# Pooled gated attention with normalisation, then an upsampled selective state-space scan

A Trainium2 kernel in raw Bass, and a series of changes to it. Each change is traced through the code, then its result is given.

In `attention_phase`, `pool` pools each of eight images into `xv` and `xh`, `act` scales them into `tg`, and `pe`, `dve` and `act` form keys, queries and values in eight chunks of 512 tokens before a softmax attention whose row maxima come from a separate score pass. The normalised tokens go through DRAM as `zn` to `mamba_phase`. There the five queues handle tiles of 512 upsampled positions: `step` advances 16 states by a scan, while `prep` readies a later tile and `post` finishes an earlier one, both spread over the indices `n` below `K`. Each queue runs its own instruction list in order. Within a phase, a handover of a buffer between queues rests on semaphore counts that reach the consumer directly or through the waits of other queues.

## The inputs

The reference program's inputs, by name, type and shape:

~~~text
x: float32 [8, 64, 128, 128]
L0_conv_Wq: float32 [64, 64]
L0_conv_bq: float32 [64]
L0_conv_Wk: float32 [64, 64]
L0_conv_bk: float32 [64]
L0_conv_dw0: float32 [64, 1, 5, 1]
L0_conv_bdw0: float32 [64]
L0_conv_pw0: float32 [64, 64]
L0_conv_bpw0: float32 [64]
L0_conv_g0: float32 [64]
L0_conv_be0: float32 [64]
L0_conv_dw1: float32 [64, 1, 1, 5]
L0_conv_bdw1: float32 [64]
L0_conv_pw1: float32 [64, 64]
L0_conv_bpw1: float32 [64]
L0_conv_g1: float32 [64]
L0_conv_be1: float32 [64]
L0_conv_Wh: float32 [64, 128]
L0_conv_bh: float32 [64]
L0_conv_Wo: float32 [64, 64]
L0_conv_bo: float32 [64]
L0_conv_Wp: float32 [64, 64]
L0_conv_bp: float32 [64]
L0_conv_gn: float32 [64]
L0_conv_bn_: float32 [64]
L1_conv_in_proj_w: float32 [256, 64]
L1_conv_conv_w: float32 [128, 4]
L1_conv_conv_b: float32 [128]
L1_conv_x_proj_w: float32 [36, 128]
L1_conv_dt_proj_w: float32 [128, 4]
L1_conv_dt_proj_b: float32 [128]
L1_conv_A_log: float32 [128, 16]
L1_conv_D: float32 [128]
L1_conv_out_proj_w: float32 [64, 128]
L1_conv_proj_w: float32 [64, 64]
L1_conv_proj_b: float32 [64]
L1_conv_ln_g: float32 [64]
L1_conv_ln_b: float32 [64]
~~~

## The kernel

This version passes the check below. Parts that the changes do not touch are left out, as marked.

~~~python
from contextlib import ExitStack
import numpy as np
import concourse.bass as bass
from concourse import mybir
F32 = mybir.dt.float32
BF16 = mybir.dt.bfloat16
ALU = mybir.AluOpType
ACT = mybir.ActivationFunctionType
AX = mybir.AxisListType
LN_EXP = "natural_log_exp_and_others"
P = 128
B, C, H, W = 8, 64, 128, 128
HP, WP = H // 2, W // 2
N = HP * WP
TB = 512
NQ = N // TB
KT = N // P
MAX_ROW_T = 20
PADH = HP + 4
D = 128
S = 16
TAPS = 4
EPS = 1e-5
INV_STD = float(1.0 / np.sqrt(1.0 + 1e-5))
TILES = B * H * W // TB
TPI = TILES // B
PAIRS = TPI // 2
HEAD = 64
TAIL = 576
LAYOUT = [
# ... lines 31 to 44 left out
NCOL = _o
def operand(tile, name):
    o, r, c = AT[name]
    return tile[0:r, o:o + c]
def attention_phase(nc, x, small, sel, zn):
    with ExitStack() as ctx:
        def sb(name, shape, dt=F32):
            return ctx.enter_context(nc.sbuf_tensor(name, shape, dt))
        def psum(name):
            return ctx.enter_context(nc.psum_tensor(name, [P, TB], F32))
        def sem(name):
            return ctx.enter_context(nc.semaphore(name))
# ... lines 57 to 154 left out
        def _(sp):
# ... lines 156 to 161 left out
            def load_x(b, first):
                with sp.Fori(0, 4) as c2:
                    for s in range(2):
                        sp.wait_ge(pooled[s], (b * 4 + c2) * 2)
                        for h in range(2):
                            sp.dma_start(xin[s][64 * h:64 * h + 64, :, :].rearrange("p h w -> p (h w)"),
                                         x[b, :, bass.ds((c2 * 2 + s) * 2048, 2048)]).then_inc(x_in[s], 16)
            def store_zn(b):
                with sp.Fori(0, NQ // 2) as j2:
                    for s in range(2):
                        sp.wait_ge(zn_ready[s], b * (NQ // 2) + j2 + 1)
                        dst = zn[bass.ds(HEAD + b * N + (j2 * 2 + s) * TB, TB), :]
                        sp.dma_start(dst.rearrange("(q p) c -> p q c", p=P),
                                     znb[s][:, :, :]).then_inc(zn_out[s], 16)
            load_x(0, True)
            with sp.Fori(0, B - 1) as b:
                load_x(b + 1, False)
                store_zn(b)
            store_zn(B - 1)
            for s in range(2):
                sp.wait_ge(zn_out[s], 16 * B * NQ // 2)
            sp.wait_ge(pads_out, 16 * (1 + TAIL // 64))
        @block.gpsimd
        def _(pool):
            pool.memset(zeros[:, :], 0.0).then_inc(zeroed, 1)
            pool.memset(xb[:, :], 0.0).then_inc(zeroed, 1)
            pool.memset(v[:, :, C:C + 1], 1.0).then_inc(zeroed, 1)
            pool.wait_ge(zeroed, 3)
            with pool.Fori(0, B) as b:
                pool.wait_ge(tap_h, b * 5)
                pool.wait_ge(v_mm, b * NQ)
                pool.wait_ge(tg_ready, b * 2 * NQ)
                pool.wait_ge(tap_v, b * NQ * 5)
                pool.sem_inc(pool_passed, 1)
                with pool.Fori(0, 4) as c2:
                    for s in range(2):
                        c = c2 * 2 + s
                        pool.wait_ge(x_in[s], (b * 4 + c2 + 1) * 32)
                        pool.wait_ge(pooled[1 - s], (b * 4 + c2 + s) * 2)
                        pool.tensor_tensor(rowsum[:, :, :], xin[s][:, 0:16:2, :], xin[s][:, 1:16:2, :],
                                           ALU.add).then_inc(rows_added, 1)
                        pool.wait_ge(rows_added, (b * 4 + c2) * 2 + s + 1)
                        pool.tensor_tensor(xv[:, bass.ds(2 + c * 8, 8), :], rowsum[0:64, :, 0:W:2],
                                           rowsum[0:64, :, 1:W:2], ALU.add).then_inc(pooled[s], 1)
                        pool.tensor_tensor(xh[:, bass.ds(c * 8, 8), 2:2 + WP], rowsum[64:128, :, 0:W:2],
                                           rowsum[64:128, :, 1:W:2], ALU.add).then_inc(pooled[s], 1)
                yh = yc[64:128, :].rearrange("p (h w) -> p h w", w=WP)
                pool.wait_ge(pooled[0], (b + 1) * 8)
                pool.wait_ge(pooled[1], (b + 1) * 8)
                pool.wait_ge(gelu_done, b * NQ)
                pool.wait_ge(ph_mm, b * NQ)
                pool.wait_ge(setup_v, 4)
                for k in range(5):
                    tap = dwq[64:128, k:k + 1].unsqueeze(2).broadcast_to([64, HP, WP])
                    to = yh if k == 0 else yg[64:128, :].rearrange("p (h w) -> p h w", w=WP)
                    if k >= 2:
                        pool.wait_ge(tap_h, b * 5 + k)
# ... lines 219 to 223 left out
        def _(dve):
# ... lines 225 to 235 left out
            dve.wait_ge(setup_p, 2)
            dve.tensor_scalar(wc[:, :], st[0][:, 0:P], C ** -0.5, None, ALU.mult).then_inc(setup_v, 1)
            dve.tensor_scalar(bqq[:, 0:1], st[1][:, 0:1], w("bh"), C ** -0.5, ALU.add, ALU.mult).then_inc(setup_v, 1)
            def vertical(b, ch):
                yv = yc[0:64, bass.ds(ch * TB, TB)].rearrange("p (h w) -> p h w", w=WP)
                for k in range(5):
                    rows = xv[:, bass.ds(ch * 8 + k, 8), :]
                    if k == 0:
                        dve.wait_ge(gelu_done, b * NQ)
                        dve.tensor_scalar(yv, rows, dwq[0:64, 0:1], None, ALU.mult).then_inc(tap_v, 1)
                    else:
                        dve.wait_ge(tap_v, (b * NQ + ch) * 5 + k)
                        dve.scalar_tensor_tensor(yv, rows, dwq[0:64, k:k + 1], yv, ALU.mult,
                                                 ALU.add).then_inc(tap_v, 1)
            def maxima(g):
                for t in range(32):
                    dve.wait_ge(s1_mm, g * 32 + t + 1)
                    dve.tensor_reduce(mpart[:, t:t + 1], s1[t % 2][:, :], AX.X, ALU.max).then_inc(s1_max, 1)
                    if t % 8 == 7:
                        qb = t // 8
                        dve.wait_ge(s1_max, g * 32 + t + 1)
                        if t == 7:
                            dve.wait_ge(mrow_mm, g)
                        dve.tensor_reduce(mq[:, qb:qb + 1], mpart[:, t - 7:t + 1], AX.X,
                                          ALU.max).then_inc(mq_done, 1)
            def normalise(b, j2, s):
# ... lines 262 to 265 left out
                for qb in range(4):
                    vq = v[:, bass.ds((j2 * 2 + s) * 4 + qb, 1), 0:C].rearrange("p a c -> p (a c)")
                    dve.scalar_tensor_tensor(z[:, qb, :], zt[:, qb, 0:C], rden[:, qb:qb + 1], vq,
                                             ALU.mult, ALU.add).then_inc(z_step, 1)
# ... lines 270 to 272 left out
                dve.wait_ge(z_step, g * 9 + 9)
                dve.sem_inc(dve_passed, 1)
                for qb in range(4):
                    dve.bn_aggr(mv[:, qb, :], stats[:, qb, :]).then_inc(var_done, 1)
# ... lines 277 to 288 left out
            def mean(b):
                for s in range(2):
                    dve.wait_ge(pooled[s], (b + 1) * 8)
                dve.wait_ge(tg_ready, b * 2 * NQ)
                dve.tensor_reduce(gsum[0:64, :], xv[:, 2:2 + HP, :], AX.XY, ALU.add).then_inc(gap_v, 1)
                dve.wait_ge(gap_v, b * 3 + 1)
                for half in range(2):
                    dve.tensor_scalar(gapf[64 * half:64 * half + 64, :], gsum[0:64, :], 1.0 / (16 * N), None,
                                      ALU.mult).then_inc(gap_v, 1)
            def image(b, more):
                for ch in range(NQ):
                    g = b * NQ + ch
                    cols = slice(ch * TB, ch * TB + TB)
                    dve.wait_ge(sig_done, g + 1)
                    dve.wait_ge(k_mm, g + 1)
                    dve.wait_ge(kf_done, g)
                    dve.scalar_tensor_tensor(kb[:, :], s1[ch % 2][:, :], w("bk"), sg[ch % 2][:, :], ALU.add,
                                             ALU.mult).then_inc(kb_done[ch % 2], 1)
                    dve.wait_ge(kb_done[ch % 2], b * (NQ // 2) + ch // 2 + 1)
                    dve.tensor_tensor(kf[:, cols], kb[:, :], tg[:, cols], ALU.add).then_inc(kf_done, 1)
                    dve.wait_ge(v_mm, g + 1)
                    dve.tensor_tensor(v[:, ch * 4:ch * 4 + 4, 0:C],
                                      vb[:, 0:4 * C].rearrange("p (t c) -> p t c", c=C),
                                      w("bo").unsqueeze(1).broadcast_to([P, 4, C]), ALU.add).then_inc(v_done, 1)
                    if ch > 0:
                        middle(g - 1, ch - 1)
                middle(b * NQ + NQ - 1, NQ - 1)
                dve.wait_ge(ka_done, (b + 1) * NQ)
# ... lines 317 to 323 left out
                if more:
                    mean(b + 1)
                    vertical(b + 1, 0)
                with dve.Fori(0, NQ // 2 - 1) as j2:
                    for s in range(2):
                        maxima(b * NQ + j2 * 2 + s + 2)
# ... lines 330 to 336 left out
            def middle(g, ch):
                cols = slice(ch * TB, ch * TB + TB)
                dve.wait_ge(kh_done, g + 1)
                dve.tensor_tensor(ka[64:128, cols], kf[64:128, cols], ka[64:128, cols],
                                  ALU.subtract).then_inc(ka_done, 1)
            mean(0)
            with dve.Fori(0, NQ) as ch:
                vertical(0, ch)
            with dve.Fori(0, B - 1) as b:
                image(b, True)
            image(B - 1, False)
        @block.scalar
        def _(act):
            def exps(g, next_cols, rest):
                for t in range(KT):
                    if t == MAX_ROW_T and next_cols is not None:
                        max_row(g + 1, next_cols)
                    if t == KT - 6 and rest:
                        rstds(g - 1)
                    act.wait_ge(st_mm, g * KT + t + 1)
                    if t >= 3:
                        act.wait_ge(pv_mm, g * KT + t - 2)
                    act.activation(prob[t % 3][:, :], st[t % 2][:, :], ACT.Exp).then_inc(exp_done, 1)
            def max_row(g, cols):
                act.wait_ge(mrow_mm, g + 1)
                act.mul(qf[64:65, cols], rb[0:1, :], -1.0).then_inc(mrow_done, 1)
            def outputs(g):
                act.wait_ge(pv_mm, (g + 1) * KT)
                act.wait_ge(zt_mm, g)
                act.copy(osb[0:C + 1, :], ob[0:C + 1, :]).then_inc(o_done, 1)
            def rstds(g):
                act.wait_ge(var_done, g * 4 + 4)
                act.activation(lnv[:, :], mv[:, :, 1], ACT.Ln, bias=w("eps")).then_inc(setup_a, 1)
                act.wait_ge(setup_a, g + 1)
                act.activation(rstd[:, :], lnv[:, :], ACT.Exp, scale=-0.5).then_inc(rstd_done, 1)
            def keys(b, ch):
                g = b * NQ + ch
                act.wait_ge(q_mm, g + 1)
                act.wait_ge(kb_done[ch % 2], b * (NQ // 2) + ch // 2)
                act.activation(sg[ch % 2][:, :], st[ch % 2][:, :], ACT.Sigmoid, bias=w("bq")).then_inc(sig_done, 1)
                if ch > 0:
                    act.wait_ge(kf_done, g)
                    act.copy(ka[:, (ch - 1) * TB:ch * TB], kf[:, (ch - 1) * TB:ch * TB]).then_inc(kh_done, 1)
            act.wait_ge(small_in, 16)
            with act.Fori(0, B) as b:
                act.wait_ge(gap_v, b * 3 + 3)
                for ch in range(NQ):
# ... lines 384 to 386 left out
                    act.activation(tg[0:64, cols].rearrange("p (h w) -> p h w", w=WP),
                                   xv[:, 2 + ch * 8:10 + ch * 8, :], ACT.Copy,
                                   scale=gapf[0:64, :]).then_inc(tg_ready, 1)
                    act.activation(tg[64:128, cols].rearrange("p (h w) -> p h w", w=WP),
                                   xh[:, rows, 2:2 + WP], ACT.Copy, scale=gapf[64:128, :]).then_inc(tg_ready, 1)
                    if ch > 0:
                        keys(b, ch - 1)
                keys(b, NQ - 1)
                act.wait_ge(kf_done, b * NQ + NQ)
                act.copy(ka[:, N - TB:N], kf[:, N - TB:N]).then_inc(kh_done, 1)
                act.wait_ge(tap_v, (b + 1) * NQ * 5)
                act.wait_ge(tap_h, (b + 1) * 5)
                act.wait_ge(setup_v, 10)
                for ch in range(NQ + 1):
                    if ch < NQ:
                        cols = slice(ch * TB, ch * TB + TB)
                        act.activation(yg[:, cols], yc[:, cols], ACT.Gelu, bias=w("bdw")).then_inc(gelu_done, 1)
                    if ch > 0:
                        k = ch - 1
                        cols = slice(k * TB, k * TB + TB)
                        act.wait_ge(ph_mm, b * NQ + k + 1)
                        act.activation(qf[:, cols], s1[k % 2][:, :], ACT.Identity, bias=bqq[:, 0:1])\
                           .then_inc(qf_done[k % 2], 1)
                        act.wait_ge(qf_done[k % 2], b * (NQ // 2) + k // 2 + 1)
                        act.copy(qh[:, cols], qf[:, cols]).then_inc(qh_done, 1)
                act.preload_act_table_set(LN_EXP)
                act.wait_ge(qm_done, (b + 1) * NQ)
# ... lines 414 to 425 left out
        def _(pe):
# ... lines 427 to 435 left out
            def score_block(t, j):
                qb, kc = t // 8, t % 8
                q = bass.ds(j * TB + qb * P, P)
                keys = ka[:, kc * TB:kc * TB + TB]
                pe.matmul(s1[t % 2][:, :], qh[:, q], keys, start=True, stop=False)
                pe.matmul(s1[t % 2][:, :], qm[:, q], keys, start=False, stop=True).then_inc(s1_mm, 1)
            def maxima_blocks(g, j, t):
                pe.wait_ge(s1_max, g * 32 + t - 1) if t >= 2 else pe.wait_ge(s1_max, g * 32)
                score_block(t, j)
            def max_rows(g):
                pe.wait_ge(mq_done, g * 4 + 4)
                pe.wait_ge(mrow_done, g)
                for qb in range(4):
                    mm = pe.matmul(rb[0:1, qb * P:qb * P + P], mq[:, qb:qb + 1], w("ident"),
                                   start=True, stop=True)
                mm.then_inc(mrow_mm, 1)
            def project(g):
                pe.wait_ge(o_done, g + 1)
                pe.wait_ge(ln_step, g * 5)
                for qb in range(4):
                    mm = pe.matmul(zt[:, qb, :], osb[0:C + 1, qb * P:qb * P + P], w("wpX"), start=True, stop=True)
                mm.then_inc(zt_mm, 1)
            def chunk(g, j, ahead, behind):
                pe.wait_ge(mrow_done, g + 1)
                q = qf[0:C + 1, bass.ds(j * TB, TB)]
                for t in range(KT + 2):
                    if t < KT:
# ... lines 463 to 469 left out
                    if ahead and t == MAX_ROW_T - 2:
                        max_rows(g + 1)
                    if behind and t == 3:
                        project(g - 1)
                    if t >= 2:
                        k = t - 2
                        if k == 0:
                            pe.wait_ge(o_done, g)
                        pe.wait_ge(exp_done, g * KT + k + 1)
                        pe.matmul(ob[0:C + 1, :], v[:, k, :], prob[k % 3][:, :], start=(k == 0),
                                  stop=(k == KT - 1)).then_inc(pv_mm, 1)
            with pe.Fori(0, B) as b:
                for ch in range(NQ):
                    g = b * NQ + ch
                    cols = slice(ch * TB, ch * TB + TB)
                    pe.wait_ge(tg_ready, (b * NQ + ch + 1) * 2)
                    pe.wait_ge(kb_done[ch % 2], b * (NQ // 2) + ch // 2)
                    pe.sem_inc(pe_passed, 1)
                    pe.matmul(st[ch % 2][:, :], w("wqT"), tg[0:64, cols], start=True, stop=True).then_inc(q_mm, 1)
                    pe.matmul(s1[ch % 2][:, :], w("wkT"), tg[0:64, cols], start=True, stop=True).then_inc(k_mm, 1)
                    pe.wait_ge(v_done, g)
                    pe.sem_inc(pe_passed, 1)
                    for t in range(4):
                        o = 2 * WP + (ch * 4 + t) * P
                        mm = pe.matmul(vb[:, t * C:t * C + C], xb[0:64, o:o + P], woq[:, :], start=True, stop=True)
                    mm.then_inc(v_mm, 1)
                for ch in range(NQ):
                    pe.wait_ge(kb_done[ch % 2], (b + 1) * (NQ // 2))
                    pe.wait_ge(gelu_done, b * NQ + ch + 1)
                    pe.wait_ge(qf_done[ch % 2], b * (NQ // 2) + ch // 2)
                    pe.matmul(s1[ch % 2][:, :], wc[:, :], yg[:, ch * TB:ch * TB + TB], start=True,
                              stop=True).then_inc(ph_mm, 1)
                pe.wait_ge(qm_done, (b + 1) * NQ)
                pe.wait_ge(krow, b + 1)
                pe.wait_ge(v_done, (b + 1) * NQ)
                for t in range(32):
                    maxima_blocks(b * NQ, 0, t)
                max_rows(b * NQ)
                chunk(b * NQ, 0, True, False)
                with pe.Fori(1, NQ - 1) as j:
                    chunk(b * NQ + j, j, True, True)
                chunk(b * NQ + NQ - 1, NQ - 1, False, True)
                project(b * NQ + NQ - 1)
K = 14
LEAD = 4
LAG = 2
def mamba_phase(nc, zn, small, sel, out):
    with ExitStack() as ctx:
        def sb(name, shape, dt=F32):
            return ctx.enter_context(nc.sbuf_tensor(name, shape, dt))
        def psum(name):
            return ctx.enter_context(nc.psum_tensor(name, [P, TB], F32))
        def sem(name):
            return ctx.enter_context(nc.semaphore(name))
# ... lines 524 to 541 left out
        du = [sb(f"du{i}", [P, TB]) for i in range(2)]
        bcs = [sb(f"bcs{i}", [96, TB], BF16) for i in range(2)]
        rest = sb("rest", [96, TB])
        av = sb("av", [P, TB])
# ... lines 546 to 625 left out
            def load(tau, par):
                for k in range(3):
                    sp.dma_start(zw[par][:, k, :], zn[bass.ds(HEAD + tau * P + 64 * (k - 1), P), :])\
                      .then_inc(zw_in[par], 16)
# ... lines 630 to 649 left out
        def _(pool):
            def prep(n, tau, par, first):
                if n == 9:
                    pool.wait_ge(tv_done, tau + 1)
                    pool.wait_ge(dl_done, tau)
                    pool.tensor_tensor(cv[:, :], ev[:, :], tv[:, :], ALU.subtract).then_inc(cv_done, 1)
                    pool.wait_ge(cv_done, tau + 1)
                    pool.wait_ge(lv_done, tau + 1)
                    pool.tensor_tensor(l2[:, :], lv[:, :], cv[:, :], ALU.add).then_inc(l2_done, 1)
            def post(n, g, s, k):
                if n == 7:
                    residual(g, 1 - s, k)
            def residual(g, par, k):
                pool.wait_ge(so_done, g + 1)
                pool.wait_ge(ures_done, g)
                pool.wait_ge(out_dma[par], k * 16)
                pool.tensor_tensor(ot[par][:, :], so[:, :], ures[par][:, :], ALU.add).then_inc(add_done, 1)
            def step(n, g, first):
                c = g * S + n
                pool.wait_ge(scan_done, c + 1)
                pool.wait_ge(cc_done, c + 1)
                if not first or n >= 4:
                    pool.wait_ge(sum_mm, c - 3)
                pool.tensor_tensor(pr[:, n % 4, :], h[:, n, :], cc[:, n % 8, :], ALU.mult).then_inc(prod_done, 1)
            for n in range(K):
                prep(n, 0, 0, True)
            for n in range(K):
                step(n, 0, True)
                prep(n, 1, 1, True)
            with pool.Fori(0, B) as b:
                with pool.Fori(0, PAIRS) as i:
                    for s in range(2):
                        g = b * TPI + i * 2 + s
# ... lines 683 to 690 left out
        def _(dve):
# ... lines 692 to 705 left out
            def row_weights(tau, par, k, m):
                dve.wait_ge(zw_in[par], (k + 1) * 48)
                dve.wait_ge(u_mm, tau)
                for r in range(2):
                    dve.tensor_tensor(zr[:, 2 * r:2 * r + 2, :, :],
                                      zw[par][:, r:r + 2, :].unsqueeze(2).broadcast_to([P, 2, 2, C]),
                                      rowW[:, m, 2 * r:2 * r + 2].unsqueeze(2).unsqueeze(3)
                                      .broadcast_to([P, 2, 2, C]), ALU.mult).then_inc(zr_done, 1)
            def prep(n, tau, par, k, m, first):
                if n == 1:
                    if first and tau == 0:
                        dve.memset(u2[0][0:64, 0:2], 0.0).then_inc(hist_done, 1)
                        dve.memset(u2[0][64:128, 0:3], 0.0).then_inc(hist_done, 1)
                    else:
                        dve.wait_ge(u2_done, tau * 2)
                        if not first:
                            dve.wait_ge(conv_mm, tau - 1)
                        dve.tensor_copy(u2[par][0:64, 0:2], u2[1 - par][0:64, TB:TB + 2]).then_inc(hist_done, 1)
                        dve.tensor_copy(u2[par][64:128, 0:3], u2[1 - par][64:128, TB:TB + 3])\
                            .then_inc(hist_done, 1)
                if n == 8:
                    dve.wait_ge(hi_done, tau + 1)
                    dve.tensor_tensor(rest[0:64, :], ubank[0:64, :], bcs[par][0:64, :], ALU.subtract)\
                       .then_inc(rest_done, 1)
                    dve.wait_ge(ev_done, tau + 1)
                    dve.wait_ge(cv_done, tau)
                    dve.tensor_scalar(tv[:, :], ev[:, :], 1.0, -1.0, ALU.add, ALU.add).then_inc(tv_done, 1)
                if n == 10:
                    dve.wait_ge(mid_done, tau + 1)
                    dve.tensor_tensor(bcs[par][32:64, :], rest[32:64, :], bcs[par][32:64, :], ALU.subtract)\
                       .then_inc(bcs_done, 1)
                if n == 11:
                    dve.wait_ge(rv_done, tau + 1)
                    dve.wait_ge(l2_done, tau + 1)
                    if not first:
                        dve.wait_ge(da_done, (tau - 1) * S)
                    dve.tensor_tensor(dl[par][:, :], l2[:, :], rv[:, :], ALU.add).then_inc(dl_done, 1)
                    dve.wait_ge(dl_done, tau + 1)
                    dve.wait_ge(xc_done, tau + 1)
                    dve.tensor_tensor(du[par][:, :], dl[par][:, :], xc[par][:, :], ALU.mult).then_inc(du_done, 1)
                if n == 13:
                    row_weights(tau + 1, 1 - par, k + par, m + 1)
            def post(n, g, s):
                if n == 0:
                    dve.wait_ge(u2_done, g * 2 + 2)
                    dve.wait_ge(add_done, g)
                    dve.tensor_copy(ures[s][:, :], u2[s][0:64, 2:2 + TB]).then_inc(ures_done, 1)
                if n == 2:
                    dve.wait_ge(sum_mm, (g + 1) * S)
                    dve.scalar_tensor_tensor(ya[:, :], xc[s][:, :], w("Dv"), ybank[:, :], ALU.mult,
                                             ALU.add).then_inc(ya_done, 1)
                    dve.wait_ge(ya_done, g + 1)
                    dve.wait_ge(pc_mm, g)
                    dve.tensor_tensor(yb[:, :], ya[:, :], sz[s][:, :], ALU.mult).then_inc(yb_done, 1)
                if n == 12:
                    dve.wait_ge(rs_done, g + 1)
                    dve.wait_ge(so_done, g + 1)
                    dve.scalar_tensor_tensor(qn[:, :], pbank[0:64, :], pbc[:, :], rs[:, :], ALU.add,
                                             ALU.mult).then_inc(qn_done, 1)
            def inputs(n, g, par, first):
                if not first or n >= 4:
                    dve.wait_ge(scan_done, g * S + n - 3)
                dve.wait_ge(bb_mm, g * S + n + 1)
                if n == 0:
                    dve.wait_ge(du_done, g + 1)
                dve.tensor_tensor(db[:, n % 4, :], bbank[n % 2][:, :], du[par][:, :], ALU.mult)\
                   .then_inc(db_done, 1)
            def step(n, g, par, first, fresh):
                c = g * S + n
                if n < S - 1:
                    inputs(n + 1, g, par, fresh)
                else:
                    inputs(0, g + 1, 1 - par, False)
                dve.wait_ge(db_done, c + 1)
                dve.wait_ge(da_done, c + 1)
                if not first:
                    dve.wait_ge(prod_done, c - S + 1)
                dve.tensor_tensor_scan(h[:, n, :], da[:, n % 8, :], db[:, n % 4, :], h[:, n, TB - 1:TB],
                                       ALU.mult, ALU.add).then_inc(scan_done, 1)
# ... lines 785 to 788 left out
            for n in range(K):
                step(n, 0, 0, True, True)
                prep(n, 1, 1, 0, 1, True)
            with dve.Fori(0, B) as b:
                with dve.Fori(0, PAIRS) as i:
                    for s in range(2):
                        g = b * TPI + i * 2 + s
                        for n in range(K, S):
                            step(n, g, s, True, False)
                        for n in range(K):
                            step(n, g + 1, 1 - s, False, False)
                            post(n, g, s)
                            prep(n, g + 2, s, b * PAIRS + i + 1, i * 2 + s + 2, False)
        @block.scalar
        def _(act):
            act.wait_ge(small_in, 32)
            act.preload_act_table_set(LN_EXP)
            act.activation(aexp[:, :], w("Alog"), ACT.Exp).then_inc(ini_a, 1)
            act.wait_ge(ini_v, 10)
            def prep(n, tau, par, first):
                if n == 2:
                    act.wait_ge(u_mm, tau + 1)
                    if not first:
                        act.wait_ge(ures_done, tau - 1)
                    if not first:
                        act.wait_ge(hist_done, tau * 2)
                    act.copy(u2[par][0:64, 2:2 + TB], ubank[0:64, :]).then_inc(u2_done, 1)
                    act.copy(u2[par][64:128, 3:3 + TB], ubank[64:128, :]).then_inc(u2_done, 1)
                if n == 4:
                    act.wait_ge(conv_mm, tau + 1)
                    if not first:
                        act.wait_ge(ya_done, tau - 1)
                    act.activation(xc[par][:, :], vbank[:, :], ACT.Silu, bias=w("convb")).then_inc(xc_done, 1)
                    act.wait_ge(z_mm, tau + 1)
                    if not first:
                        act.wait_ge(yb_done, tau - 1)
                    act.activation(sz[par][:, :], ubank[:, :], ACT.Silu).then_inc(sz_done, 1)
                    if not first:
                        finish(tau - 2)
                    act.preload_act_table_set(LN_EXP)
                if n == 7:
                    act.wait_ge(v_mm, tau + 1)
                    act.activation(av[:, :], vbank[:, :], ACT.Abs, bias=w("dtb")).then_inc(abs_done, 1)
                    act.wait_ge(bc_mm, tau + 1)
                    if not first:
                        act.wait_ge(cc_mm, (tau - 1) * S)
                    act.copy(bcs[par][:, :], ubank[0:96, :]).then_inc(hi_done, 1)
                    act.wait_ge(abs_done, tau + 1)
                    act.wait_ge(l2_done, tau)
                    act.activation(ev[:, :], av[:, :], ACT.Exp, scale=-1.0).then_inc(ev_done, 1)
                    act.wait_ge(ev_done, tau + 1)
                    act.activation(lv[:, :], ev[:, :], ACT.Ln, bias=1.0).then_inc(lv_done, 1)
                if n == 9:
                    act.wait_ge(dl_done, tau)
                    act.activation(rv[:, :], vbank[:, :], ACT.Relu, bias=w("dtb")).then_inc(rv_done, 1)
                    act.wait_ge(rest_done, tau + 1)
                    act.copy(bcs[par][0:64, :], rest[0:64, :]).then_inc(mid_done, 1)
            def finish(g):
                act.wait_ge(qn_done, g)
                act.wait_ge(add_done, g)
                act.activation(so[:, :], qn[:, :], ACT.Silu, bias=w("lnb"), scale=w("lng")).then_inc(so_done, 1)
            def post(n, g, s):
                if n == 6:
                    act.wait_ge(pc_mm, g + 1)
                    act.wait_ge(var_mm, g)
                    act.activation(sq[:, :], pbank[0:64, :], ACT.Square, bias=pbc[:, :]).then_inc(sq_done, 1)
                if n == 10:
                    act.wait_ge(var_mm, g + 1)
                    act.activation(lnr[64:128, :], pbank[64:128, :], ACT.Ln, bias=w("eps")[64:128, :])\
                       .then_inc(lnr_done, 1)
                    act.wait_ge(lnr_done, g + 1)
                    act.wait_ge(qn_done, g)
                    act.activation(rs[:, :], lnr[64:128, :], ACT.Exp, scale=-0.5).then_inc(rs_done, 1)
            def decay(n, g, par, first):
                c = g * S + n
                if n == 0:
                    act.wait_ge(dl_done, g + 1)
                if not first or n >= 8:
                    act.wait_ge(scan_done, c - 7)
                act.activation(da[:, n % 8, :], dl[par][:, :], ACT.Exp, scale=a[:, n:n + 1]).then_inc(da_done, 1)
            def copy_c(n, g, first):
                c = g * S + n
                act.wait_ge(cc_mm, c + 1)
                if not first or n >= 8:
                    act.wait_ge(prod_done, c - 7)
                act.copy(cc[:, n % 8, :], cbank[n % 2][:, :]).then_inc(cc_done, 1)
            def step(n, g, par, first):
                if n + LEAD < S:
                    copy_c(n + LEAD, g, first)
                    decay(n + LEAD, g, par, first)
                else:
                    copy_c(n + LEAD - S, g + 1, False)
                    decay(n + LEAD - S, g + 1, 1 - par, False)
# ... lines 882 to 886 left out
            for n in range(K):
                step(n, 0, 0, True)
                prep(n, 1, 1, True)
            with act.Fori(0, B) as b:
                with act.Fori(0, PAIRS) as i:
                    for s in range(2):
                        g = b * TPI + i * 2 + s
# ... lines 894 to 901 left out
        def _(pe):
# ... lines 903 to 905 left out
            pe.matmul(cbank[0][0:64, 0:1], w("cent"), w("projb"), start=True, stop=True).then_inc(ini_p, 1)
            pe.wait_ge(ini_v, 9)
            pe.matmul(cbank[1][:, 0:64], w("outp"), wg[:, :], start=True, stop=True).then_inc(ini_p, 1)
            pe.wait_ge(ini_v, 10)
            def prep(n, tau, par):
                if n == 0:
                    pe.wait_ge(zr_done, tau * 2 + 2)
                    pe.wait_ge(rest_done, tau)
                    for r in range(4):
                        mm = pe.matmul(ubank[:, r * P:r * P + P], zr[:, r, :, :].rearrange("p a c -> p (a c)"),
                                       w("colW"), start=True, stop=True)
                    mm.then_inc(u_mm, 1)
                if n == 3:
                    pe.wait_ge(u2_done, tau * 2 + 2)
                    pe.wait_ge(hist_done, tau * 2 + 2)
                    pe.wait_ge(rv_done, tau)
                    pe.matmul(vbank[:, :], tapw[:, 0, :], u2[par][:, 2:2 + TB], start=True, stop=False)
                    pe.matmul(vbank[:, :], tapw[:, 1, :], u2[par][:, 0:TB], start=False, stop=True)\
                      .then_inc(conv_mm, 1)
                    pe.matmul(ubank[:, :], w("inT")[0:64, P:2 * P], u2[par][0:64, 2:2 + TB], start=True,
                              stop=True).then_inc(z_mm, 1)
                if n == 6:
                    pe.wait_ge(xc_done, tau + 1)
                    pe.matmul(vbank[:, :], wdl[:, :], xc[par][:, :], start=True, stop=True).then_inc(v_mm, 1)
                    pe.wait_ge(sz_done, tau + 1)
                    pe.matmul(ubank[0:96, :], w("xpT"), xc[par][:, :], start=True, stop=True).then_inc(bc_mm, 1)
            def post(n, g):
                if n == 4:
                    pe.wait_ge(yb_done, g + 1)
                    pe.wait_ge(qn_done, g)
                    pe.matmul(pbank[0:64, :], wf[:, :], yb[:, :], start=True, stop=True).then_inc(pc_mm, 1)
                if n == 8:
                    pe.wait_ge(sq_done, g + 1)
                    pe.wait_ge(rs_done, g)
                    pe.sem_inc(pe_passed, 1)
                    pe.matmul(pbank[64:128, :], w("gavg"), sq[:, :], start=True, stop=True).then_inc(var_mm, 1)
            def spread_b(n, g, par, first):
                if not first or n >= 2:
                    pe.wait_ge(db_done, g * S + n - 1)
                pe.matmul(bbank[n % 2][:, :], selb[:, n, :], bcs[par][:, :], start=True, stop=True)\
                  .then_inc(bb_mm, 1)
            def spread_c(n, g, par, first):
                if n == 0:
                    pe.wait_ge(bcs_done, g + 1)
                    pe.wait_ge(mid_done, g + 1)
                if not first or n >= 2:
                    pe.wait_ge(cc_done, g * S + n - 1)
                pe.matmul(cbank[n % 2][:, :], selb[:, S + n, :], bcs[par][:, :], start=True, stop=True)\
                  .then_inc(cc_mm, 1)
            def add_state(n, g):
                pe.wait_ge(prod_done, g * S + n + 1)
                if n == 0:
                    pe.wait_ge(ya_done, g)
                pe.matmul(ybank[:, :], w("ident"), pr[:, n % 4, :], start=(n == 0), stop=(n == S - 1))\
                  .then_inc(sum_mm, 1)
            def step(n, g, par, first):
# ... lines 962 to 965 left out
                if n >= LAG:
                    add_state(n - LAG, g)
                elif not first:
                    add_state(n - LAG + S, g - 1)
                if n + LEAD + 1 < S:
# ... lines 971 to 979 left out
            for n in range(K):
                step(n, 0, 0, True)
                prep(n, 1, 1)
            with pe.Fori(0, B) as b:
                with pe.Fori(0, PAIRS) as i:
                    for s in range(2):
                        g = b * TPI + i * 2 + s
# ... lines 987 to 992 left out
def program(nc, x, small, sel, out):
    zn = nc.dram_tensor("zn_tokens", (HEAD + B * N + TAIL, C), F32, kind="Internal").ap()
    attention_phase(nc, x, small, sel, zn)
    mamba_phase(nc, zn, small, sel, out)
def upsampling():
    pos = np.arange(2 * HP, dtype=np.float32) * np.float32((HP - 1) / (2 * HP - 1))
    lo = np.floor(pos).astype(np.int32)
    hi = np.minimum(lo + 1, HP - 1)
    f = pos - lo.astype(np.float32)
    m = np.zeros((2 * HP, HP), np.float32)
    for i in range(2 * HP):
        m[i, lo[i]] += 1 - f[i]
        m[i, hi[i]] += f[i]
    return m
# ... lines 1007 to 1023 left out
def kernel(**inputs):
# ... lines 1025 to 1062 left out
    args = [nc.dram_tensor(n, v.shape, mybir.dt.from_np(v.dtype), kind="ExternalInput").ap()
            for n, v in arrays.items()]
    out = nc.dram_tensor("out", (B, C, H * W), F32, kind="ExternalOutput").ap()
# ... lines 1066 to 1069 left out
~~~

## The check

Each version is built for the chip and then run in the instruction-level simulator with its race detector on. The run must end, and the outputs must be finite and agree with the reference within bounds. A version can fail by a data race (a PSUM bank conflict among them), a semaphore race, a deadlock, NaN or inf, wrong values, a read of memory that it has not written, or a refusal by the build. The simulator fills memory that was never written with NaN and refuses most reads of bytes that still belong to an earlier tile.

## Change 1, to the kernel above

~~~diff
--- before.py
+++ after.py
@@ -190,7 +190,7 @@
             with pool.Fori(0, B) as b:
                 pool.wait_ge(tap_h, b * 5)
                 pool.wait_ge(v_mm, b * NQ)
-                pool.wait_ge(tg_ready, b * 2 * NQ)
+                pool.wait_ge(tg_ready, b * 2)
                 pool.wait_ge(tap_v, b * NQ * 5)
                 pool.sem_inc(pool_passed, 1)
                 with pool.Fori(0, 4) as c2:
~~~

In `attention_phase` the `pool` engine's per-image wait on `tg_ready` drops from `b * 2 * NQ` to `b * 2`. Two things are to be checked: whether every `activation` that reads the previous image's `xv` and `xh` into `tg` has finished before `pool` overwrites them, and whether the `vertical` and `mean` reads of `xv` are ordered before those same writes by the waits that `pool` makes.

`act` raises `tg_ready` twice per chunk, once for the activation that reads `xv` and once for the one that reads `xh`, so an image adds 16. The new threshold `b * 2` is 2 at image 1, which chunk 0 of image 0 already supplies. One line up stands `pool.wait_ge(v_mm, b * NQ)`. `pe` raises `v_mm` once per chunk, and it begins chunk 7 of image b-1 only after `pe.wait_ge(tg_ready, (b * NQ + ch + 1) * 2)`, which there asks for 16b. A `v_mm` of 8b therefore carries all 16b activations, and `pool` overwrites neither view early.

`vertical` raises `tap_v` five times in each of eight chunks, 40 per image, and `pool` still waits for `b * NQ * 5`. That covers every tap of image b-1. `mean` precedes the first `vertical` of its image on `dve`. Its `tensor_reduce` over `xv` raises `gap_v`, and `dve.wait_ge(gap_v, b * 3 + 1)` stands before anything later is issued. The taps behind `tap_v` thus follow that read too, so both readers are ordered before the writes.

Verdict: it passes the check.

Result: the version passed the check.

## Change 2, to the kernel above

~~~diff
--- before.py
+++ after.py
@@ -757,7 +757,7 @@
                     dve.wait_ge(ya_done, g + 1)
                     dve.wait_ge(pc_mm, g)
                     dve.tensor_tensor(yb[:, :], ya[:, :], sz[s][:, :], ALU.mult).then_inc(yb_done, 1)
-                if n == 12:
+                if n == 13:
                     dve.wait_ge(rs_done, g + 1)
                     dve.wait_ge(so_done, g + 1)
                     dve.scalar_tensor_tensor(qn[:, :], pbank[0:64, :], pbc[:, :], rs[:, :], ALU.add,
@@ -806,7 +806,7 @@
             act.activation(aexp[:, :], w("Alog"), ACT.Exp).then_inc(ini_a, 1)
             act.wait_ge(ini_v, 10)
             def prep(n, tau, par, first):
-                if n == 2:
+                if n == 1:
                     act.wait_ge(u_mm, tau + 1)
                     if not first:
                         act.wait_ge(ures_done, tau - 1)
@@ -829,18 +829,19 @@
                 if n == 7:
                     act.wait_ge(v_mm, tau + 1)
                     act.activation(av[:, :], vbank[:, :], ACT.Abs, bias=w("dtb")).then_inc(abs_done, 1)
-                    act.wait_ge(bc_mm, tau + 1)
-                    if not first:
-                        act.wait_ge(cc_mm, (tau - 1) * S)
-                    act.copy(bcs[par][:, :], ubank[0:96, :]).then_inc(hi_done, 1)
                     act.wait_ge(abs_done, tau + 1)
                     act.wait_ge(l2_done, tau)
                     act.activation(ev[:, :], av[:, :], ACT.Exp, scale=-1.0).then_inc(ev_done, 1)
                     act.wait_ge(ev_done, tau + 1)
                     act.activation(lv[:, :], ev[:, :], ACT.Ln, bias=1.0).then_inc(lv_done, 1)
-                if n == 9:
+                if n == 8:
+                    act.wait_ge(bc_mm, tau + 1)
+                    if not first:
+                        act.wait_ge(cc_mm, (tau - 1) * S)
+                    act.copy(bcs[par][:, :], ubank[0:96, :]).then_inc(hi_done, 1)
                     act.wait_ge(dl_done, tau)
                     act.activation(rv[:, :], vbank[:, :], ACT.Relu, bias=w("dtb")).then_inc(rv_done, 1)
+                if n == 9:
                     act.wait_ge(rest_done, tau + 1)
                     act.copy(bcs[par][0:64, :], rest[0:64, :]).then_inc(mid_done, 1)
             def finish(g):
@@ -848,11 +849,11 @@
                 act.wait_ge(add_done, g)
                 act.activation(so[:, :], qn[:, :], ACT.Silu, bias=w("lnb"), scale=w("lng")).then_inc(so_done, 1)
             def post(n, g, s):
-                if n == 6:
+                if n == 7:
                     act.wait_ge(pc_mm, g + 1)
                     act.wait_ge(var_mm, g)
                     act.activation(sq[:, :], pbank[0:64, :], ACT.Square, bias=pbc[:, :]).then_inc(sq_done, 1)
-                if n == 10:
+                if n == 11:
                     act.wait_ge(var_mm, g + 1)
                     act.activation(lnr[64:128, :], pbank[64:128, :], ACT.Ln, bias=w("eps")[64:128, :])\
                        .then_inc(lnr_done, 1)
@@ -915,26 +916,28 @@
                         mm = pe.matmul(ubank[:, r * P:r * P + P], zr[:, r, :, :].rearrange("p a c -> p (a c)"),
                                        w("colW"), start=True, stop=True)
                     mm.then_inc(u_mm, 1)
-                if n == 3:
+                if n == 2:
                     pe.wait_ge(u2_done, tau * 2 + 2)
                     pe.wait_ge(hist_done, tau * 2 + 2)
                     pe.wait_ge(rv_done, tau)
                     pe.matmul(vbank[:, :], tapw[:, 0, :], u2[par][:, 2:2 + TB], start=True, stop=False)
                     pe.matmul(vbank[:, :], tapw[:, 1, :], u2[par][:, 0:TB], start=False, stop=True)\
                       .then_inc(conv_mm, 1)
+                if n == 3:
                     pe.matmul(ubank[:, :], w("inT")[0:64, P:2 * P], u2[par][0:64, 2:2 + TB], start=True,
                               stop=True).then_inc(z_mm, 1)
                 if n == 6:
                     pe.wait_ge(xc_done, tau + 1)
                     pe.matmul(vbank[:, :], wdl[:, :], xc[par][:, :], start=True, stop=True).then_inc(v_mm, 1)
+                if n == 7:
                     pe.wait_ge(sz_done, tau + 1)
                     pe.matmul(ubank[0:96, :], w("xpT"), xc[par][:, :], start=True, stop=True).then_inc(bc_mm, 1)
             def post(n, g):
-                if n == 4:
+                if n == 5:
                     pe.wait_ge(yb_done, g + 1)
                     pe.wait_ge(qn_done, g)
                     pe.matmul(pbank[0:64, :], wf[:, :], yb[:, :], start=True, stop=True).then_inc(pc_mm, 1)
-                if n == 8:
+                if n == 9:
                     pe.wait_ge(sq_done, g + 1)
                     pe.wait_ge(rs_done, g)
                     pe.sem_inc(pe_passed, 1)
~~~

Several `prep` and `post` stages of `mamba_phase` move by one step of `n`, and the `conv_mm`/`z_mm`, `v_mm`/`bc_mm` and `hi_done`/`lv_done` groups are split. Two things are to be checked: whether each moved wait can be met without the in-order engines waiting on each other in a cycle, and whether `ubank` and `vbank` keep each result until its last reader has finished.

In `prep`, `act` at `n == 1` needs `u_mm` from `pe` at 0, `ures_done` from `dve` at 0 and `hist_done` of the earlier tile. `pe` at 2 needs `u2_done` and `hist_done` from 1; `act` at 4 needs `conv_mm` and `z_mm` from 2 and 3; `pe` at 7 needs `sz_done` from 4; `act` at 8 needs `bc_mm` from 7. In `post` the order is `yb_done` 2, `pc_mm` 5, `sq_done` 7, `var_mm` 9, `rs_done` 11, `qn_done` 13. Among these stages only `hi_done` joins two engines at one index, 8, and there `act` waits on `bc_mm`, `cc_mm` and `dl_done`, none of which comes from `dve` at 8. Every other edge among them leads forward, so no circle closes.

`ubank` takes z after `pe` waited for `u2_done`, takes the `xpT` product after `sz_done`, and takes the next u after `rest_done`, which itself follows `hi_done`. `vbank` takes the `wdl` product after `xc_done` and the next convolution after `rv_done`. `act` waits for `abs_done` before the Relu is issued, so that count covers both readers.

Verdict: it passes the check.

Result: the version passed the check.

## Change 3, on top of change 2

~~~diff
--- before.py
+++ after.py
@@ -723,10 +723,11 @@
                         dve.tensor_copy(u2[par][0:64, 0:2], u2[1 - par][0:64, TB:TB + 2]).then_inc(hist_done, 1)
                         dve.tensor_copy(u2[par][64:128, 0:3], u2[1 - par][64:128, TB:TB + 3])\
                             .then_inc(hist_done, 1)
-                if n == 8:
+                if n == 9:
                     dve.wait_ge(hi_done, tau + 1)
                     dve.tensor_tensor(rest[0:64, :], ubank[0:64, :], bcs[par][0:64, :], ALU.subtract)\
                        .then_inc(rest_done, 1)
+                if n == 8:
                     dve.wait_ge(ev_done, tau + 1)
                     dve.wait_ge(cv_done, tau)
                     dve.tensor_scalar(tv[:, :], ev[:, :], 1.0, -1.0, ALU.add, ALU.add).then_inc(tv_done, 1)
@@ -929,15 +930,14 @@
                 if n == 6:
                     pe.wait_ge(xc_done, tau + 1)
                     pe.matmul(vbank[:, :], wdl[:, :], xc[par][:, :], start=True, stop=True).then_inc(v_mm, 1)
-                if n == 7:
                     pe.wait_ge(sz_done, tau + 1)
                     pe.matmul(ubank[0:96, :], w("xpT"), xc[par][:, :], start=True, stop=True).then_inc(bc_mm, 1)
             def post(n, g):
-                if n == 5:
+                if n == 4:
                     pe.wait_ge(yb_done, g + 1)
                     pe.wait_ge(qn_done, g)
                     pe.matmul(pbank[0:64, :], wf[:, :], yb[:, :], start=True, stop=True).then_inc(pc_mm, 1)
-                if n == 9:
+                if n == 8:
                     pe.wait_ge(sq_done, g + 1)
                     pe.wait_ge(rs_done, g)
                     pe.sem_inc(pe_passed, 1)
~~~

The subtraction into `rest[0:64, :]` moves to `n == 9` on `dve`, and `bc_mm`, `pc_mm` and `var_mm` each move one step earlier on `pe`. Two things are to be checked: whether the chain `hi_done`, `rest_done`, `mid_done`, `bcs_done` completes without a cycle between `dve` and `act`, and whether the earlier matmuls write `ubank` and `pbank` only after their previous readers have finished.

`act` raises `hi_done` at `n == 8` after `bc_mm`, which `pe` now gives at 6. `dve` at 8 forms `tv` from `ev_done`, raised by `act` at 7. At 9 `dve` waits for `hi_done` and raises `rest_done`; `act` at 9 waits for that count and raises `mid_done`; `dve` at 10 waits for `mid_done` and raises `bcs_done`. The subtraction at 9 needs `act` only through 8, and the scan at 9 needs `da_done` from `decay(n + LEAD, ...)`, issued by `act` at 5. The two queues alternate and never wait on each other at once.

`bc_mm` overwrites `ubank[0:96, :]` behind `pe.wait_ge(sz_done, tau + 1)`, and the Silu that raises it is the only reader of z. The product then stays until the next tile's `pe.wait_ge(rest_done, tau)`. `pc_mm` waits for `qn_done` at g, and the previous `qn` follows `rs_done`, `var_mm` and `sq_done`, so both readers of `pbank[0:64, :]` have ended. `var_mm` waits for `rs_done` at g, which follows `lnr_done`, the reader of `pbank[64:128, :]`.

Verdict: it passes the check.

Result: the version passed the check.

## Change 4, on top of change 2

~~~diff
--- before.py
+++ after.py
@@ -723,10 +723,11 @@
                         dve.tensor_copy(u2[par][0:64, 0:2], u2[1 - par][0:64, TB:TB + 2]).then_inc(hist_done, 1)
                         dve.tensor_copy(u2[par][64:128, 0:3], u2[1 - par][64:128, TB:TB + 3])\
                             .then_inc(hist_done, 1)
-                if n == 8:
+                if n == 9:
                     dve.wait_ge(hi_done, tau + 1)
                     dve.tensor_tensor(rest[0:64, :], ubank[0:64, :], bcs[par][0:64, :], ALU.subtract)\
                        .then_inc(rest_done, 1)
+                if n == 8:
                     dve.wait_ge(ev_done, tau + 1)
                     dve.wait_ge(cv_done, tau)
                     dve.tensor_scalar(tv[:, :], ev[:, :], 1.0, -1.0, ALU.add, ALU.add).then_inc(tv_done, 1)
@@ -853,7 +854,7 @@
                     act.wait_ge(pc_mm, g + 1)
                     act.wait_ge(var_mm, g)
                     act.activation(sq[:, :], pbank[0:64, :], ACT.Square, bias=pbc[:, :]).then_inc(sq_done, 1)
-                if n == 11:
+                if n == 10:
                     act.wait_ge(var_mm, g + 1)
                     act.activation(lnr[64:128, :], pbank[64:128, :], ACT.Ln, bias=w("eps")[64:128, :])\
                        .then_inc(lnr_done, 1)
@@ -916,14 +917,13 @@
                         mm = pe.matmul(ubank[:, r * P:r * P + P], zr[:, r, :, :].rearrange("p a c -> p (a c)"),
                                        w("colW"), start=True, stop=True)
                     mm.then_inc(u_mm, 1)
-                if n == 2:
+                if n == 3:
                     pe.wait_ge(u2_done, tau * 2 + 2)
                     pe.wait_ge(hist_done, tau * 2 + 2)
                     pe.wait_ge(rv_done, tau)
                     pe.matmul(vbank[:, :], tapw[:, 0, :], u2[par][:, 2:2 + TB], start=True, stop=False)
                     pe.matmul(vbank[:, :], tapw[:, 1, :], u2[par][:, 0:TB], start=False, stop=True)\
                       .then_inc(conv_mm, 1)
-                if n == 3:
                     pe.matmul(ubank[:, :], w("inT")[0:64, P:2 * P], u2[par][0:64, 2:2 + TB], start=True,
                               stop=True).then_inc(z_mm, 1)
                 if n == 6:
~~~

The subtraction into `rest[0:64, :]` moves to `n == 9`, the `lnr` and `rs` activations to `n == 10`, and `conv_mm` rejoins `z_mm` at `n == 3`. Two things are to be checked: whether `act` at `n == 10` receives `var_mm` without `pe` needing later `act` work, and whether `rest_done` and `mid_done` are reached without `dve` and `act` blocking each other.

`pe` raises `var_mm` at `n == 9`. Before it, `post` on `pe` waits for `sq_done` at g + 1, which `act` gives at 7 after `pc_mm` from 5, and for `rs_done` at g, which the previous tile's pass gave. `act` at 10 then needs `var_mm` from 9 and `qn_done` at g from the previous tile's 13. The rejoined convolution waits at 3 for `u2_done` and `hist_done`, both from 1, and for `rv_done` of the earlier tile; `act` uses `conv_mm` and `z_mm` at 4. What these `prep` and `post` stages of `pe` take from `act` in the same pass comes from 1, 4 and 7, so `var_mm` does not await `act` at 10 of that pass.

`hi_done` leaves `act` at 8. `dve` at 9 subtracts and raises `rest_done`, `act` at 9 copies and raises `mid_done`, and `dve` at 10 takes it. The scan at 9 needs `da_done` from `decay` issued by `act` at 5, while `decay` at 9 needs `scan_done` only through state 5. Neither queue holds what the other awaits, and both counts are reached.

Verdict: it passes the check.

Result: the version passed the check.

## Change 5, on top of change 2

~~~diff
--- before.py
+++ after.py
@@ -479,10 +479,11 @@
                         pe.matmul(ob[0:C + 1, :], v[:, k, :], prob[k % 3][:, :], start=(k == 0),
                                   stop=(k == KT - 1)).then_inc(pv_mm, 1)
             with pe.Fori(0, B) as b:
+                pe.wait_ge(tg_ready, b * 2 + 2)
+                pe.sem_inc(pe_passed, 1)
                 for ch in range(NQ):
                     g = b * NQ + ch
                     cols = slice(ch * TB, ch * TB + TB)
-                    pe.wait_ge(tg_ready, (b * NQ + ch + 1) * 2)
                     pe.wait_ge(kb_done[ch % 2], b * (NQ // 2) + ch // 2)
                     pe.sem_inc(pe_passed, 1)
                     pe.matmul(st[ch % 2][:, :], w("wqT"), tg[0:64, cols], start=True, stop=True).then_inc(q_mm, 1)
@@ -493,12 +494,13 @@
                         o = 2 * WP + (ch * 4 + t) * P
                         mm = pe.matmul(vb[:, t * C:t * C + C], xb[0:64, o:o + P], woq[:, :], start=True, stop=True)
                     mm.then_inc(v_mm, 1)
-                for ch in range(NQ):
-                    pe.wait_ge(kb_done[ch % 2], (b + 1) * (NQ // 2))
-                    pe.wait_ge(gelu_done, b * NQ + ch + 1)
-                    pe.wait_ge(qf_done[ch % 2], b * (NQ // 2) + ch // 2)
-                    pe.matmul(s1[ch % 2][:, :], wc[:, :], yg[:, ch * TB:ch * TB + TB], start=True,
-                              stop=True).then_inc(ph_mm, 1)
+                with pe.Fori(0, NQ // 2) as c2:
+                    for s in range(2):
+                        ch = c2 * 2 + s
+                        pe.wait_ge(gelu_done, b * NQ + ch + 1)
+                        pe.wait_ge(qf_done[s], b * (NQ // 2) + c2)
+                        pe.matmul(s1[s][:, :], wc[:, :], yg[:, bass.ds(ch * TB, TB)], start=True,
+                                  stop=True).then_inc(ph_mm, 1)
                 pe.wait_ge(qm_done, (b + 1) * NQ)
                 pe.wait_ge(krow, b + 1)
                 pe.wait_ge(v_done, (b + 1) * NQ)
@@ -723,10 +725,11 @@
                         dve.tensor_copy(u2[par][0:64, 0:2], u2[1 - par][0:64, TB:TB + 2]).then_inc(hist_done, 1)
                         dve.tensor_copy(u2[par][64:128, 0:3], u2[1 - par][64:128, TB:TB + 3])\
                             .then_inc(hist_done, 1)
-                if n == 8:
+                if n == 9:
                     dve.wait_ge(hi_done, tau + 1)
                     dve.tensor_tensor(rest[0:64, :], ubank[0:64, :], bcs[par][0:64, :], ALU.subtract)\
                        .then_inc(rest_done, 1)
+                if n == 8:
                     dve.wait_ge(ev_done, tau + 1)
                     dve.wait_ge(cv_done, tau)
                     dve.tensor_scalar(tv[:, :], ev[:, :], 1.0, -1.0, ALU.add, ALU.add).then_inc(tv_done, 1)
~~~

On `pe` one `tg_ready` wait per image replaces the per-chunk wait, the `ph_mm` loop becomes a `Fori` without its `kb_done` wait, and `rest` moves to `n == 9`. Two things are to be checked: whether each chunk of `tg` is written before the `wqT` and `wkT` matmuls read it, and whether `gelu_done` orders `dve`'s reads of `s1` before the `ph_mm` matmuls overwrite it.

`act` fills `tg` chunk by chunk and raises `tg_ready` twice per chunk: to 2 after chunk 0, and to 3 once `tg[0:64, cols]` of chunk 1 is written. In image 0 the only wait of `pe` on that counter is now `pe.wait_ge(tg_ready, b * 2 + 2)`, which passes at 2. Chunk 0 is covered. Before the chunk 1 matmul with `w("wqT")`, `pe` waits for `kb_done[1]` at 0 and has waited for `v_done` at 0; both hold from the start. The matmul can read columns 512 to 1023 of `tg` while they are unwritten. From image 1 on the threshold 2b + 2 is below the 16b already reached, so even chunk 0 is unordered, but image 0 comes first.

`act` waits for `kf_done` at b * NQ + NQ before the first Gelu, and each `kf` add follows a `kb_done` wait on `dve`. A `gelu_done` of b * NQ + 1 therefore carries all eight reads of `s1`, so that loop is ordered. `rest` at 9 follows `hi_done` from 8 without a circle. The missing order on `tg` remains: `pe` reads chunk 1 in a race with `act`.

Verdict: it fails with a data race.

Result: the version failed with a data race.

~~~text
RaceCondition: Single-core race (core 0)
READ(tg) without proper synchronization with prior op WRITE(tg) which is Activation instruction #3, but this READ is only synchronized with Activation instructions through #2.
Prior Instruction I-2456 : ACT Activation out=[dt.float32@tg_set+512:[[4096, 64], [1, 512]]] in=[dt.float32@xb_set+640:[[4352, 64], [1, 512]], 0, dt.float32@gapf_set:[[1, 64], [1, 1]], 0] func=ActivationFunctionType.Copy  update:S[tg_ready]++1
Current Instruction I-3176 :  PE Matmult out=[dt.float32@st1_set:[[512, 128], [1, 512]]] in=[dt.float32@tg_set+512:[[4096, 64], [1, 512]], dt.float32@a_small_set+128:[[2579, 64], [1, 128]]] start_tensor_calc=True stop_tensor_calc=True tile_size=(64, 128) tile_position=(0, 0)  update:S[q_mm]++1
~~~
